# Gated cross-attention with residual, then a normalised sign-weight feed-forward block

A Trainium2 kernel in raw Bass, and a series of changes to it. Each change is traced through the code, then its result is given.

The kernel treats 16 batch rows as eight groups of two, with `G` = 8 and `L` = 7, and overlaps neighbouring groups across the engines. The tensor engine projects, transposes and attends into PSUM banks; the scalar engine evicts most of them and takes the exponential; the vector engine does statistics, residuals and clipping; Pool does small per-row terms and bias adds. Work buffers such as `y_scaled`, `y_biased` and `y_clip` have two slots chosen by `g % 2`, while `x1_sb` and `out_sb` hold all rows. All order between engines comes from counted semaphores: the vector engine clips and adds groups 0 to 4 and 6, Pool does group 5, and the rows of group 7 are finished one by one. The sync queue loads most of the inputs and stores each group of `out_sb` after a count on `out_done` or `pool_out_done`.

## The inputs

The reference program's inputs, by name, type and shape:

~~~text
x: float32 [16, 128, 256]
ctx_1024: float32 [16, 128, 256]
mask_BxS2_bk0: bool [16, 128]
g_xattn: float32 [1]
g_ffn: float32 [1]
L0_xattn_Wq: float32 [256, 256]
L0_xattn_bq: float32 [256]
L0_xattn_Wk: float32 [256, 256]
L0_xattn_bk: float32 [256]
L0_xattn_Wo: float32 [256, 256]
L0_xattn_bo: float32 [256]
L0_ffn_weights: float32 [256, 256]
L0_ffn_scale: float32 [256]
L0_ffn_bias: float32 [256]
~~~

## The kernel

This version passes the check below.

~~~python
from contextlib import ExitStack
import concourse.bass as bass
from concourse import mybir
ALU = mybir.AluOpType
ACT = mybir.ActivationFunctionType
AX = mybir.AxisListType
F32 = mybir.dt.float32
F32R = mybir.dt.float32r
U8 = mybir.dt.uint8
P = 128
WARM_UP = 18
EPS = 1e-5
CLIP = 100.0
MASKED = 3.0e38
CEILING = 1.5e38
def gated_xattn_ffn(nc, x, ctx, mask, g_xattn, g_ffn, wq, bq, wk, bk, wo, bo, w_ffn, scale_ffn, bias_ffn, out):
    B, S, D = x.shape
    assert S == P and ctx.shape[1] == P
    DC = D // P
    GB = 2
    G = B // GB
    T = GB * P
    L = G - 1
    x_rows = x.rearrange("b s d -> s b d")
    ctx_rows = ctx.rearrange("b s d -> s b d")
    out_rows = out.rearrange("b s d -> s b d")
    with ExitStack() as stack:
        def sb(name, shape, dt=F32):
            return stack.enter_context(nc.sbuf_tensor(name, shape, dt))
        def sem(name):
            return stack.enter_context(nc.semaphore(name))
        def bank(name):
            return stack.enter_context(nc.psum_tensor(name, [P, 512], F32))
        xT_bank, cT_bank, k_bank, z_bank = bank("ps_xT"), bank("ps_cT"), bank("ps_K"), bank("ps_Z")
        s_banks, o_bank, f_bank = [bank("ps_S0"), bank("ps_S1")], bank("ps_O"), bank("ps_F")
        by_chunk = lambda b: b[:, :].rearrange("p (c t) -> p c t", c=DC)
        by_row = lambda b: b[:, :].rearrange("p (b d) -> p b d", b=GB)
        ps_xT, ps_cT, ps_K = by_chunk(xT_bank), by_chunk(cT_bank), by_chunk(k_bank)
        ps_Z, ps_O, ps_F = by_row(z_bank), by_row(o_bank), by_row(f_bank)
        ps_wT = by_chunk(f_bank)
        last_O, last_F = [ps_O[:, 0], k_bank[:, 0:D]], [ps_F[:, 0], z_bank[:, 0:D]]
        last_x1T = [ps_xT[:, :, 0:P], ps_cT[:, :, P:2 * P]]
        ps_S = [s[:, 0:P] for s in s_banks]
        ps_PT = [s[:, P:2 * P] for s in s_banks]
        x_sb, ctx_sb = sb("x_sb", [P, B, D]), sb("ctx_sb", [P, B, D])
        xb_sb, x1_sb, out_sb = sb("xb_sb", [P, B, D]), sb("x1_sb", [P, B, D]), sb("out_sb", [P, B, D])
        xn = sb("xn", [P, B, D])
        mask_u8, mask_add = sb("mask_u8", [P, B, P], U8), sb("mask_add", [P, B, P])
        bn_x, bn_1 = sb("bn_x", [P, B, 6]), sb("bn_1", [P, B, 6])
        mv_x, mv_1 = sb("mv_x", [P, B, 2]), sb("mv_1", [P, B, 2])
        ve_x, ve_1 = sb("ve_x", [P, B]), sb("ve_1", [P, B])
        mr_x, nmr_x = sb("mr_x", [P, B]), sb("nmr_x", [P, B])
        rstd_x, rstd_1 = sb("rstd_x", [P, B]), sb("rstd_1", [P, B])
        smin, psum_p, recip_p = sb("smin", [P, B]), sb("psum_p", [P, B]), sb("recip_p", [P, B])
        xT = sb("xT", [P, 2, DC, T])
        cT_hi, cT_lo = sb("cT_hi", [P, 2, DC, T], F32R), sb("cT_lo", [P, 2, DC, T], F32R)
        K_sb = sb("K_sb", [P, 2, DC, T])
        Z_sb = sb("Z_sb", [P, 2, GB, D])
        t_sb, p_sb, PT_sb = sb("t_sb", [P, 2, GB, P]), sb("p_sb", [P, 2, GB, P]), sb("PT_sb", [P, 2, GB, P])
        x1T_hi, x1T_lo = sb("x1T_hi", [P, 2, DC, T], F32R), sb("x1T_lo", [P, 2, DC, T], F32R)
        y_scaled, y_biased, y_clip = (sb(n, [P, 2, GB, D]) for n in ("y_scaled", "y_biased", "y_clip"))
        wq_sb, wk_sb, wo_sb = sb("wq_sb", [P, DC, D]), sb("wk_sb", [P, DC, D]), sb("wo_sb", [P, DC, D])
        wq_neg = sb("wq_neg", [P, DC, D])
        w_sb, w_sign2, w_mid = sb("w_sb", [P, DC, D]), sb("w_sign2", [P, DC, D]), sb("w_mid", [P, DC, D])
        wqk_hi, wqk_lo = sb("wqk_hi", [P, DC, D], F32R), sb("wqk_lo", [P, DC, D], F32R)
        woT_hi, woT_lo = sb("woT_hi", [P, DC, D], F32R), sb("woT_lo", [P, DC, D], F32R)
        wT = sb("wT", [P, DC, D], F32R)
        wq_sum, wq_off, w_sum, w_mean = (sb(n, [P, DC]) for n in ("wq_sum", "wq_off", "w_sum", "w_mean"))
        vec_rows = sb("vec_rows", [2 * DC, P])
        bq_mean, bk_col, u_col = sb("bq_mean", [P, DC]), sb("bk_col", [P, DC]), sb("u_col", [P, DC])
        bo_sb, bo_g = sb("bo_sb", [P, D]), sb("bo_g", [P, D])
        scale_sb, scale_g = sb("scale_sb", [P, D]), sb("scale_g", [P, D])
        bias_sb, bias_g = sb("bias_sb", [P, 1, D]), sb("bias_g", [P, 1, D])
        gates, tanh_g = sb("gates", [P, 2]), sb("tanh_g", [P, 2])
        lim_pos, lim = sb("lim_pos", [P, 1]), sb("lim", [P, 2])
        ident, minus_half = sb("ident", [P, P]), sb("minus_half", [P, GB])
        ps_vec, ps_u = o_bank[:, 0:2 * DC], o_bank[:, 16:16 + DC]
        x_loaded, ctx_loaded = [sem(f"x_loaded{g}") for g in range(G)], [sem(f"ctx_loaded{g}") for g in range(G)]
        wq_loaded, wk_loaded, vecs_loaded, wo_loaded, w_loaded = (
            sem(n) for n in ("wq_loaded", "wk_loaded", "vecs_loaded", "wo_loaded", "w_loaded"))
        gates_loaded, bo_loaded, scale_loaded, bias_loaded, mask_loaded, stored = (
            sem(n) for n in ("gates_loaded", "bo_loaded", "scale_loaded", "bias_loaded", "mask_loaded", "stored"))
        zeroed, ident_ready, half_ready, mask_ready, tanh_ready = (
            sem(n) for n in ("zeroed", "ident_ready", "half_ready", "mask_ready", "tanh_ready"))
        bo_g_ready, affine_ready, lim_pos_ready, lim_ready = (
            sem(n) for n in ("bo_g_ready", "affine_ready", "lim_pos_ready", "lim_ready"))
        wq_sum_ready, ps_vec_ready, bq_ready, bk_ready, wq_off_ready, wq_neg_ready = (
            sem(n) for n in ("wq_sum_ready", "ps_vec_ready", "bq_ready", "bk_ready", "wq_off_ready", "wq_neg_ready"))
        ps_wqk_ready, wqk_hi_ready, wqk_lo_ready, ps_u_ready, u_ready = (
            sem(n) for n in ("ps_wqk_ready", "wqk_hi_ready", "wqk_lo_ready", "ps_u_ready", "u_ready"))
        ps_woT_ready, woT_hi_ready, woT_lo_ready = (sem(n) for n in ("ps_woT_ready", "woT_hi_ready", "woT_lo_ready"))
        sign2_ready, w_sum_ready, w_mean_ready, w_mid_ready, ps_wT_ready, wT_ready = (
            sem(n) for n in ("sign2_ready", "w_sum_ready", "w_mean_ready", "w_mid_ready", "ps_wT_ready", "wT_ready"))
        xT_prod, cT_prod, K_prod, Z_prod, S_prod, PT_prod, O_prod, x1T_prod, F_prod = (
            sem(n) for n in ("xT_prod", "cT_prod", "K_prod", "Z_prod", "S_prod", "PT_prod", "O_prod", "x1T_prod", "F_prod"))
        bn_x_done, mv_x_done, ve_x_done, rstd_x_done, mr_x_done, nmr_x_done, xn_done, xb_done = (
            sem(n) for n in ("bn_x_done", "mv_x_done", "ve_x_done", "rstd_x_done", "mr_x_done", "nmr_x_done", "xn_done",
                             "xb_done"))
        bn_1_done, mv_1_done, ve_1_done, rstd_1_done = (
            sem(n) for n in ("bn_1_done", "mv_1_done", "ve_1_done", "rstd_1_done"))
        xT_done, cT_hi_done, cT_lo_done, K_done, Z_done = (
            sem(n) for n in ("xT_done", "cT_hi_done", "cT_lo_done", "K_done", "Z_done"))
        t_done, p_done, PT_done, recip_done, x1_done = (
            sem(n) for n in ("t_done", "p_done", "PT_done", "recip_done", "x1_done"))
        x1T_hi_done, x1T_lo_done, scaled_done, biased_done, clip_done, out_done, pool_clip_done, pool_out_done, pool_biased_done = (
            sem(n) for n in ("x1T_hi_done", "x1T_lo_done", "scaled_done", "biased_done", "clip_done", "out_done",
                             "pool_clip_done", "pool_out_done", "pool_biased_done"))
        rows = lambda g: slice(g * GB, (g + 1) * GB)
        block = stack.enter_context(nc.Block())
        @block.sync
        def _(sp):
            def load_x(g):
                sp.dma_start(x_sb[:, rows(g), :], x_rows[:, rows(g), :]).then_inc(x_loaded[g], 16)
            def load_ctx(g):
                sp.dma_start(ctx_sb[:, rows(g), :], ctx_rows[:, rows(g), :]).then_inc(ctx_loaded[g], 16)
            sp.dma_start(wq_sb[:], wq.rearrange("(c p) d -> p c d", p=P)).then_inc(wq_loaded, 16)
            load_ctx(0)
            load_x(0)
            load_x(1)
            load_ctx(1)
            sp.dma_start(mask_u8[:], mask.rearrange("(o b) k -> o b k", o=1).to_broadcast([P, B, P])
                         ).then_inc(mask_loaded, 16)
            sp.dma_start(w_sb[:], w_ffn.rearrange("(c p) d -> p c d", p=P)).then_inc(w_loaded, 16)
            sp.dma_start(bo_sb[:], bo.rearrange("(o d) -> o d", o=1).to_broadcast([P, D])).then_inc(bo_loaded, 16)
            sp.dma_start(scale_sb[:], scale_ffn.rearrange("(o d) -> o d", o=1).to_broadcast([P, D])
                         ).then_inc(scale_loaded, 16)
            sp.dma_start(bias_sb[:, 0, :], bias_ffn.rearrange("(o d) -> o d", o=1).to_broadcast([P, D])
                         ).then_inc(bias_loaded, 16)
            for g in range(2, G):
                load_x(g)
                load_ctx(g)
            for g in range(L):
                if g == L - 2:
                    sp.wait_ge(pool_out_done, GB)
                else:
                    sp.wait_ge(out_done, g + 1 if g < L - 2 else g)
                sp.dma_start(out_rows[:, rows(g), :], out_sb[:, rows(g), :]).then_inc(stored, 16)
            for b in range(GB):
                sp.wait_ge(out_done, L - 1 + b + 1)
                sp.dma_start(out_rows[:, L * GB + b, :], out_sb[:, L * GB + b, :]).then_inc(stored, 16)
            sp.wait_ge(stored, 16 * (G + 1))
        @block.scalar
        def _(act):
            act.dma_start(wk_sb[:], wk.rearrange("(c p) d -> p c d", p=P)).then_inc(wk_loaded, 16)
            for k, v in enumerate((bq, bk)):
                act.dma_start(vec_rows[k * DC:(k + 1) * DC, :], v.rearrange("(c p) -> c p", p=P)).then_inc(vecs_loaded, 16)
            act.dma_start(wo_sb[:], wo.rearrange("(c p) d -> p c d", p=P)).then_inc(wo_loaded, 16)
            def evict_cT_hi(g):
                act.wait_ge(cT_prod, g + 1)
                nc.scalar.copy(cT_hi[:, g % 2], ps_cT).then_inc(cT_hi_done, 1)
            def normalise_x(g):
                act.wait_ge(nmr_x_done, g + 1)
                for b in range(GB):
                    r = g * GB + b
                    nc.scalar.activation(xn[:, r], x_sb[:, r], ACT.Identity, scale=rstd_x[:, r:r + 1],
                                         bias=nmr_x[:, r:r + 1]).then_inc(xn_done, 1)
            def evict_xT(g):
                act.wait_ge(xT_prod, g + 1)
                nc.scalar.copy(xT[:, g % 2], ps_xT).then_inc(xT_done, 1)
            def evict_K(g):
                act.wait_ge(K_prod, g + 1)
                for m in range(DC):
                    nc.scalar.activation(K_sb[:, g % 2, m], ps_K[:, m], ACT.Identity, bias=u_col[:, m:m + 1]
                                         ).then_inc(K_done, 1)
            def evict_Z(g):
                act.wait_ge(Z_prod, g + 1)
                nc.scalar.copy(Z_sb[:, g % 2], ps_Z).then_inc(Z_done, 1)
            def exp(g):
                for b in range(GB):
                    r = g * GB + b
                    act.wait_ge(t_done, r + 1)
                    nc.scalar.activation(p_sb[:, g % 2, b], t_sb[:, g % 2, b], ACT.Exp, scale=-1.0,
                                         bias=smin[:, r:r + 1], accum_out=psum_p[:, r:r + 1]).then_inc(p_done, 1)
            def evict_PT(g):
                for b in range(GB):
                    act.wait_ge(PT_prod, GB * g + b + 1)
                    nc.scalar.copy(PT_sb[:, g % 2, b], ps_PT[b]).then_inc(PT_done, 1)
            def evict_x1T_hi(g):
                act.wait_ge(x1T_prod, g + 1)
                nc.scalar.copy(x1T_hi[:, g % 2], ps_xT).then_inc(x1T_hi_done, 1)
            def evict_last_x1T_hi(b):
                act.wait_ge(x1T_prod, L + b + 1)
                nc.scalar.copy(x1T_hi[:, L % 2, :, b * P:(b + 1) * P], last_x1T[b]).then_inc(x1T_hi_done, 1)
            evict_cT_hi(0)
            act.wait_ge(gates_loaded, 32)
            nc.scalar.activation(tanh_g[:], gates[:], ACT.Tanh).then_inc(tanh_ready, 1)
            act.wait_ge(ps_wqk_ready, 1)
            nc.scalar.copy(wqk_hi[:], ps_K).then_inc(wqk_hi_ready, 1)
            act.wait_ge(ps_woT_ready, 1)
            act.wait_ge(tanh_ready, 1)
            nc.scalar.activation(woT_hi[:], by_chunk(z_bank), ACT.Identity, scale=tanh_g[:, 0:1]).then_inc(woT_hi_ready, 1)
            normalise_x(0)
            act.wait_ge(u_ready, 1)
            evict_K(0)
            evict_xT(0)
            evict_Z(0)
            for i in range(G + 1):
                if 1 <= i < G:
                    evict_K(i)
                if 1 <= i < G:
                    evict_x1T_hi(i - 1)
                elif i == G:
                    for b in range(GB):
                        evict_last_x1T_hi(b)
                if i + 1 < G:
                    normalise_x(i + 1)
                if 1 <= i < G:
                    evict_Z(i)
                if i < G:
                    exp(i)
                if i + 1 < G:
                    evict_cT_hi(i + 1)
                if i == 0:
                    act.wait_ge(ps_wT_ready, 1)
                    nc.scalar.copy(wT[:], ps_wT).then_inc(wT_ready, 1)
                if i < G:
                    evict_PT(i)
                if i + 1 < G:
                    evict_xT(i + 1)
        @block.gpsimd
        def _(pool):
            nc.gpsimd.memset(ident[:], 0.0).then_inc(zeroed, 1)
            nc.gpsimd.memset(minus_half[:], -0.5).then_inc(half_ready, 1)
            pool.wait_ge(zeroed, 1)
            nc.gpsimd.affine_select(out=ident[:], in_=ident[:], compare_op=ALU.not_equal, fill=1.0, base=0,
                                    pattern=[[-1, P]], channel_multiplier=1).then_inc(ident_ready, 1)
            for k, v in enumerate((g_xattn, g_ffn)):
                pool.dma_start(gates[:, k:k + 1], v.rearrange("(o d) -> o d", o=1).to_broadcast([P, 1])
                               ).then_inc(gates_loaded, 16)
            def norm_of_x(g):
                pool.wait_ge(mv_x_done, GB * (g + 1))
                nc.gpsimd.tensor_scalar(ve_x[:, rows(g)], mv_x[:, rows(g), 1], EPS, None, ALU.add).then_inc(ve_x_done, 1)
                pool.wait_ge(ve_x_done, g + 1)
                nc.gpsimd.tensor_tensor(rstd_x[:, rows(g)], ve_x[:, rows(g)], minus_half[:], ALU.pow).then_inc(rstd_x_done, 1)
                pool.wait_ge(rstd_x_done, g + 1)
                nc.gpsimd.tensor_tensor(mr_x[:, rows(g)], mv_x[:, rows(g), 0], rstd_x[:, rows(g)], ALU.mult).then_inc(mr_x_done, 1)
                pool.wait_ge(mr_x_done, g + 1)
                nc.gpsimd.tensor_scalar(nmr_x[:, rows(g)], mr_x[:, rows(g)], -1.0, 1.0, ALU.mult, ALU.add
                                        ).then_inc(nmr_x_done, 1)
            def rstd_of_x1(g):
                pool.wait_ge(mv_1_done, GB * (g + 1))
                nc.gpsimd.tensor_scalar(ve_1[:, rows(g)], mv_1[:, rows(g), 1], EPS, None, ALU.add).then_inc(ve_1_done, 1)
                pool.wait_ge(ve_1_done, g + 1)
                nc.gpsimd.tensor_tensor(rstd_1[:, rows(g)], ve_1[:, rows(g)], minus_half[:], ALU.pow).then_inc(rstd_1_done, 1)
            def rstd_of_last_x1(b):
                r = L * GB + b
                pool.wait_ge(mv_1_done, r + 1)
                nc.gpsimd.tensor_scalar(ve_1[:, r:r + 1], mv_1[:, r:r + 1, 1], EPS, None, ALU.add).then_inc(ve_1_done, 1)
                pool.wait_ge(ve_1_done, L + b + 1)
                nc.gpsimd.tensor_tensor(rstd_1[:, r:r + 1], ve_1[:, r:r + 1], minus_half[:, 0:1], ALU.pow
                                        ).then_inc(rstd_1_done, 1)
            def add_last_bias(b):
                pool.wait_ge(scaled_done, GB * L + b + 1)
                nc.gpsimd.tensor_tensor(y_biased[:, L % 2, b], y_scaled[:, L % 2, b], bias_g[:, 0], ALU.add
                                        ).then_inc(pool_biased_done, 1)
            def clip_and_add(g):
                for b in range(GB):
                    pool.wait_ge(biased_done, GB * g + b + 1)
                    nc.gpsimd.tensor_scalar(y_clip[:, g % 2, b], y_biased[:, g % 2, b], lim[:, 0:1], lim[:, 1:2],
                                            ALU.min, ALU.max).then_inc(pool_clip_done, 1)
                for b in range(GB):
                    pool.wait_ge(pool_clip_done, b + 1)
                    nc.gpsimd.tensor_tensor(out_sb[:, GB * g + b], y_clip[:, g % 2, b], x1_sb[:, GB * g + b], ALU.add
                                            ).then_inc(pool_out_done, 1)
            def mask_terms(g):
                nc.gpsimd.tensor_scalar(mask_add[:, rows(g)], mask_u8[:, rows(g)], MASKED, 1.0, ALU.mult, ALU.mult
                                        ).then_inc(mask_ready, 1)
            def add_bo(g):
                for b in range(GB):
                    r = g * GB + b
                    nc.gpsimd.tensor_tensor(xb_sb[:, r], x_sb[:, r], bo_g[:], ALU.add).then_inc(xb_done, 1)
            def add_bias(g):
                for b in range(GB):
                    pool.wait_ge(scaled_done, GB * g + b + 1)
                    nc.gpsimd.tensor_tensor(y_biased[:, g % 2, b], y_scaled[:, g % 2, b], bias_g[:, 0], ALU.add
                                            ).then_inc(biased_done, 1)
            pool.wait_ge(half_ready, 1)
            norm_of_x(0)
            pool.wait_ge(mask_loaded, 16)
            mask_terms(0)
            norm_of_x(1)
            pool.wait_ge(tanh_ready, 1)
            pool.wait_ge(bo_loaded, 16)
            nc.gpsimd.tensor_scalar(bo_g[:], bo_sb[:], tanh_g[:, 0:1], 1.0, ALU.mult, ALU.mult).then_inc(bo_g_ready, 1)
            pool.wait_ge(bo_g_ready, 1)
            add_bo(0)
            pool.wait_ge(scale_loaded, 16)
            nc.gpsimd.tensor_scalar(scale_g[:], scale_sb[:], tanh_g[:, 1:2], 1.0, ALU.mult, ALU.mult
                                    ).then_inc(affine_ready, 1)
            pool.wait_ge(bias_loaded, 16)
            nc.gpsimd.tensor_scalar(bias_g[:, 0], bias_sb[:, 0], tanh_g[:, 1:2], 1.0, ALU.mult, ALU.mult
                                    ).then_inc(affine_ready, 1)
            nc.gpsimd.tensor_scalar(lim_pos[:], tanh_g[:, 1:2], CLIP, 1.0, ALU.mult, ALU.mult).then_inc(lim_pos_ready, 1)
            pool.wait_ge(lim_pos_ready, 1)
            nc.gpsimd.tensor_scalar(lim[:, 0:1], tanh_g[:, 1:2], -CLIP, lim_pos[:], ALU.mult, ALU.max).then_inc(lim_ready, 1)
            nc.gpsimd.tensor_scalar(lim[:, 1:2], tanh_g[:, 1:2], -CLIP, lim_pos[:], ALU.mult, ALU.min).then_inc(lim_ready, 1)
            pool.wait_ge(affine_ready, 2)
            for i in range(G + 1):
                if i >= 2:
                    add_bias(i - 2)
                if 1 <= i < G:
                    rstd_of_x1(i - 1)
                    if i == L:
                        pool.wait_ge(lim_ready, 2)
                        clip_and_add(L - 2)
                elif i == G:
                    for b in range(GB):
                        rstd_of_last_x1(b)
                    add_last_bias(1)
                if i + 1 < G:
                    mask_terms(i + 1)
                    add_bo(i + 1)
                if i + 2 < G:
                    norm_of_x(i + 2)
        @block.vector
        def _(dve):
            def stats_x(g):
                dve.wait_ge(x_loaded[g], 16)
                for b in range(GB):
                    nc.vector.bn_stats(bn_x[:, g * GB + b], x_sb[:, g * GB + b]).then_inc(bn_x_done, 1)
                for b in range(GB):
                    dve.wait_ge(bn_x_done, GB * g + b + 1)
                    nc.vector.bn_aggr(mv_x[:, g * GB + b], bn_x[:, g * GB + b]).then_inc(mv_x_done, 1)
            def stats_x1(g):
                for b in range(GB):
                    dve.wait_ge(x1_done, GB * g + b + 1)
                    nc.vector.bn_stats(bn_1[:, g * GB + b], x1_sb[:, g * GB + b]).then_inc(bn_1_done, 1)
                for b in range(GB):
                    dve.wait_ge(bn_1_done, GB * g + b + 1)
                    nc.vector.bn_aggr(mv_1[:, g * GB + b], bn_1[:, g * GB + b]).then_inc(mv_1_done, 1)
            def split_cT(g):
                dve.wait_ge(cT_hi_done, g + 1)
                nc.vector.tensor_tensor(cT_lo[:, g % 2], ps_cT, cT_hi[:, g % 2].bitcast(F32), ALU.subtract
                                        ).then_inc(cT_lo_done, 1)
            def split_x1T(g):
                dve.wait_ge(x1T_hi_done, g + 1)
                nc.vector.tensor_tensor(x1T_lo[:, g % 2], ps_xT, x1T_hi[:, g % 2].bitcast(F32), ALU.subtract
                                        ).then_inc(x1T_lo_done, 1)
            def mask_and_min(g):
                dve.wait_ge(mask_ready, g + 1)
                for b in range(GB):
                    r = g * GB + b
                    dve.wait_ge(S_prod, r + 1)
                    nc.vector.tensor_tensor_reduce(t_sb[:, g % 2, b], ps_S[b], mask_add[:, r], 1.0, CEILING,
                                                   ALU.add, ALU.min, smin[:, r:r + 1]).then_inc(t_done, 1)
            def residual(g):
                dve.wait_ge(p_done, GB * (g + 1))
                nc.vector.reciprocal(recip_p[:, rows(g)], psum_p[:, rows(g)]).then_inc(recip_done, 1)
                dve.wait_ge(recip_done, g + 1)
                dve.wait_ge(xb_done, GB * (g + 1))
                dve.wait_ge(O_prod, g + 1)
                for b in range(GB):
                    r = g * GB + b
                    nc.vector.scalar_tensor_tensor(out=x1_sb[:, r], in0=ps_O[:, b], scalar=recip_p[:, r:r + 1],
                                                   in1=xb_sb[:, r], op0=ALU.mult, op1=ALU.add).then_inc(x1_done, 1)
            def last_x1(b):
                r = L * GB + b
                dve.wait_ge(p_done, r + 1)
                nc.vector.reciprocal(recip_p[:, r:r + 1], psum_p[:, r:r + 1]).then_inc(recip_done, 1)
                dve.wait_ge(recip_done, L + b + 1)
                dve.wait_ge(xb_done, r + 1)
                dve.wait_ge(O_prod, L + b + 1)
                nc.vector.scalar_tensor_tensor(out=x1_sb[:, r], in0=last_O[b], scalar=recip_p[:, r:r + 1],
                                               in1=xb_sb[:, r], op0=ALU.mult, op1=ALU.add).then_inc(x1_done, 1)
            def stats_last_x1(b):
                r = L * GB + b
                dve.wait_ge(x1_done, r + 1)
                nc.vector.bn_stats(bn_1[:, r], x1_sb[:, r]).then_inc(bn_1_done, 1)
            def aggregate_last_x1(b):
                r = L * GB + b
                dve.wait_ge(bn_1_done, r + 1)
                nc.vector.bn_aggr(mv_1[:, r], bn_1[:, r]).then_inc(mv_1_done, 1)
            def split_last_x1T(b):
                dve.wait_ge(x1T_hi_done, L + b + 1)
                t = slice(b * P, (b + 1) * P)
                nc.vector.tensor_tensor(x1T_lo[:, L % 2, :, t], last_x1T[b], x1T_hi[:, L % 2, :, t].bitcast(F32),
                                        ALU.subtract).then_inc(x1T_lo_done, 1)
            def scale_last_y(b):
                r = L * GB + b
                dve.wait_ge(rstd_1_done, L + b + 1)
                dve.wait_ge(F_prod, L + b + 1)
                nc.vector.scalar_tensor_tensor(out=y_scaled[:, L % 2, b], in0=last_F[b], scalar=rstd_1[:, r:r + 1],
                                               in1=scale_g[:], op0=ALU.mult, op1=ALU.mult).then_inc(scaled_done, 1)
            def clip_and_add_last(b):
                r = L * GB + b
                if b == 0:
                    dve.wait_ge(biased_done, r + 1)
                else:
                    dve.wait_ge(pool_biased_done, 1)
                nc.vector.tensor_scalar(y_clip[:, L % 2, b], y_biased[:, L % 2, b], lim[:, 0:1], lim[:, 1:2],
                                        ALU.min, ALU.max).then_inc(clip_done, 1)
                dve.wait_ge(clip_done, L - 1 + b + 1)
                nc.vector.tensor_tensor(out_sb[:, r], y_clip[:, L % 2, b], x1_sb[:, r], ALU.add).then_inc(out_done, 1)
            def scale_y(g):
                if g == 0:
                    dve.wait_ge(affine_ready, 1)
                dve.wait_ge(rstd_1_done, g + 1)
                dve.wait_ge(F_prod, g + 1)
                for b in range(GB):
                    r = g * GB + b
                    nc.vector.scalar_tensor_tensor(out=y_scaled[:, g % 2, b], in0=ps_F[:, b], scalar=rstd_1[:, r:r + 1],
                                                   in1=scale_g[:], op0=ALU.mult, op1=ALU.mult).then_inc(scaled_done, 1)
            def clip_and_add(g):
                if g == 0:
                    dve.wait_ge(lim_ready, 2)
                dve.wait_ge(biased_done, GB * (g + 1))
                nc.vector.tensor_scalar(y_clip[:, g % 2], y_biased[:, g % 2], lim[:, 0:1], lim[:, 1:2], ALU.min, ALU.max
                                        ).then_inc(clip_done, 1)
                dve.wait_ge(clip_done, g + 1 if g < L - 2 else g)
                nc.vector.tensor_tensor(out_sb[:, rows(g)], y_clip[:, g % 2], x1_sb[:, rows(g)], ALU.add
                                        ).then_inc(out_done, 1)
            dve.wait_ge(wq_loaded, 16)
            nc.vector.tensor_reduce(wq_sum[:], wq_sb[:], AX.X, ALU.add).then_inc(wq_sum_ready, 1)
            dve.wait_ge(ps_vec_ready, 1)
            nc.vector.tensor_scalar(bq_mean[:], ps_vec[:, 0:DC], 1.0 / D, None, ALU.mult).then_inc(bq_ready, 1)
            nc.vector.tensor_copy(bk_col[:], ps_vec[:, DC:2 * DC]).then_inc(bk_ready, 1)
            dve.wait_ge(bq_ready, 1)
            dve.wait_ge(wq_sum_ready, 1)
            nc.vector.scalar_tensor_tensor(out=wq_off[:], in0=wq_sum[:], scalar=1.0 / D, in1=bq_mean[:],
                                           op0=ALU.mult, op1=ALU.subtract).then_inc(wq_off_ready, 1)
            dve.wait_ge(wq_off_ready, 1)
            for c in range(DC):
                nc.vector.tensor_scalar(wq_neg[:, c], wq_sb[:, c], -1.0, wq_off[:, c:c + 1], ALU.mult, ALU.add
                                        ).then_inc(wq_neg_ready, 1)
            split_cT(0)
            stats_x(0)
            dve.wait_ge(wqk_hi_ready, 1)
            nc.vector.tensor_tensor(wqk_lo[:], ps_K, wqk_hi[:].bitcast(F32), ALU.subtract).then_inc(wqk_lo_ready, 1)
            dve.wait_ge(woT_hi_ready, 1)
            nc.vector.scalar_tensor_tensor(out=woT_lo[:], in0=by_chunk(z_bank), scalar=tanh_g[:, 0:1],
                                           in1=woT_hi[:].bitcast(F32), op0=ALU.mult, op1=ALU.subtract
                                           ).then_inc(woT_lo_ready, 1)
            dve.wait_ge(ps_u_ready, 1)
            nc.vector.tensor_copy(u_col[:], ps_u).then_inc(u_ready, 1)
            stats_x(1)
            dve.wait_ge(w_loaded, 16)
            nc.vector.tensor_scalar(w_sign2[:], w_sb[:], 0.0, 2.0, ALU.is_ge, ALU.mult).then_inc(sign2_ready, 1)
            dve.wait_ge(sign2_ready, 1)
            nc.vector.tensor_reduce(w_sum[:], w_sign2[:], AX.X, ALU.add).then_inc(w_sum_ready, 1)
            dve.wait_ge(w_sum_ready, 1)
            nc.vector.tensor_scalar(w_mean[:], w_sum[:], 1.0 / D, None, ALU.mult).then_inc(w_mean_ready, 1)
            dve.wait_ge(w_mean_ready, 1)
            for c in range(DC):
                nc.vector.tensor_scalar(w_mid[:, c], w_sign2[:, c], w_mean[:, c:c + 1], None, ALU.subtract
                                        ).then_inc(w_mid_ready, 1)
            for i in range(G):
                if i >= 1:
                    residual(i - 1)
                    stats_x1(i - 1)
                if i + 2 < G:
                    stats_x(i + 2)
                if i >= 1:
                    split_x1T(i - 1)
                if i < G:
                    mask_and_min(i)
                if 2 <= i < L:
                    clip_and_add(i - 2)
                if i + 1 < G:
                    split_cT(i + 1)
                if i >= 1:
                    scale_y(i - 1)
            for b in range(GB):
                last_x1(b)
            stats_last_x1(0)
            aggregate_last_x1(0)
            stats_last_x1(1)
            split_last_x1T(0)
            aggregate_last_x1(1)
            split_last_x1T(1)
            clip_and_add(L - 1)
            for b in range(GB):
                scale_last_y(b)
            dve.wait_ge(scaled_done, GB * L + 1)
            nc.vector.tensor_tensor(y_biased[:, L % 2, 0], y_scaled[:, L % 2, 0], bias_g[:, 0], ALU.add
                                    ).then_inc(biased_done, 1)
            for b in range(GB):
                clip_and_add_last(b)
        @block.tensor
        def _(pe):
            def transposes(dst, src):
                for b in range(GB):
                    for c in range(DC):
                        last = nc.tensor.transpose(dst[:, c, b * P:(b + 1) * P], src[:, b, c * P:(c + 1) * P], ident[:])
                return last
            def accumulate(dst, pairs):
                for n, (lhsT, rhs) in enumerate(pairs):
                    last = nc.tensor.matmul(dst, lhsT, rhs, start=(n == 0), stop=(n == len(pairs) - 1))
                return last
            def transpose_x(g):
                pe.wait_ge(xn_done, GB * (g + 1))
                if g >= 2:
                    pe.wait_ge(x1T_lo_done, g - 1)
                elif g == 1:
                    pe.wait_ge(xT_done, 1)
                transposes(ps_xT, xn[:, rows(g)]).then_inc(xT_prod, 1)
            def transpose_ctx(g):
                pe.wait_ge(ctx_loaded[g], 16)
                if g >= 1:
                    pe.wait_ge(cT_lo_done, g)
                transposes(ps_cT, ctx_sb[:, rows(g)]).then_inc(cT_prod, 1)
            def transpose_x1(g):
                pe.wait_ge(x1_done, GB * (g + 1))
                pe.wait_ge(xT_done, min(g + 2, G))
                transposes(ps_xT, x1_sb[:, rows(g)]).then_inc(x1T_prod, 1)
            def project_K(g):
                pe.wait_ge(cT_lo_done, g + 1)
                if g >= 1:
                    pe.wait_ge(K_done, DC * g)
                else:
                    pe.wait_ge(wqk_lo_ready, 1)
                for m in range(DC):
                    pairs = []
                    for c in range(DC):
                        w_hi, w_lo = (w[:, c, m * P:(m + 1) * P] for w in (wqk_hi, wqk_lo))
                        pairs += [(w_hi, cT_hi[:, g % 2, c]), (w_hi, cT_lo[:, g % 2, c]), (w_lo, cT_hi[:, g % 2, c])]
                    last = accumulate(ps_K[:, m], pairs)
                last.then_inc(K_prod, 1)
            def project_Z(g, batches=range(GB)):
                pe.wait_ge(cT_lo_done, g + 1)
                if g >= 1:
                    pe.wait_ge(Z_done, g)
                else:
                    pe.wait_ge(woT_lo_ready, 1)
                for b in batches:
                    pairs = []
                    for c in range(DC):
                        c_hi, c_lo = (t[:, g % 2, c, b * P:(b + 1) * P] for t in (cT_hi, cT_lo))
                        pairs += [(c_hi, woT_hi[:, c]), (c_hi, woT_lo[:, c]), (c_lo, woT_hi[:, c])]
                    last = accumulate(ps_Z[:, b], pairs)
                if GB - 1 in batches:
                    last.then_inc(Z_prod, 1)
            def scores(g):
                pe.wait_ge(xT_done, g + 1)
                pe.wait_ge(K_done, DC * (g + 1))
                for b in range(GB):
                    if g >= 1:
                        pe.wait_ge(PT_done, GB * (g - 1) + b + 1)
                    accumulate(ps_S[b], [(xT[:, g % 2, c, b * P:(b + 1) * P], K_sb[:, g % 2, c, b * P:(b + 1) * P])
                                         for c in range(DC)]).then_inc(S_prod, 1)
            def transpose_p(g):
                for b in range(GB):
                    pe.wait_ge(p_done, GB * g + b + 1)
                    nc.tensor.transpose(ps_PT[b], p_sb[:, g % 2, b], ident[:]).then_inc(PT_prod, 1)
            def attend(g):
                pe.wait_ge(Z_done, g + 1)
                if g >= 1:
                    pe.wait_ge(x1_done, GB * g)
                for b in range(GB):
                    pe.wait_ge(PT_done, GB * g + b + 1)
                    last = nc.tensor.matmul(ps_O[:, b], PT_sb[:, g % 2, b], Z_sb[:, g % 2, b], start=True, stop=True)
                last.then_inc(O_prod, 1)
            def ffn(g):
                pe.wait_ge(x1T_lo_done, g + 1)
                if g >= 1:
                    pe.wait_ge(scaled_done, GB * g)
                else:
                    pe.wait_ge(wT_ready, 1)
                for b in range(GB):
                    pairs = []
                    for c in range(DC):
                        pairs += [(t[:, g % 2, c, b * P:(b + 1) * P], wT[:, c]) for t in (x1T_hi, x1T_lo)]
                    last = accumulate(ps_F[:, b], pairs)
                last.then_inc(F_prod, 1)
            def finish_last():
                for b in range(GB):
                    pe.wait_ge(p_done, GB * L + b + 1)
                    nc.tensor.transpose(ps_PT[b], p_sb[:, L % 2, b], ident[:]).then_inc(PT_prod, 1)
                pe.wait_ge(Z_done, G)
                pe.wait_ge(x1_done, GB * L)
                for b in range(GB):
                    pe.wait_ge(PT_done, GB * L + b + 1)
                    nc.tensor.matmul(last_O[b], PT_sb[:, L % 2, b], Z_sb[:, L % 2, b], start=True, stop=True
                                     ).then_inc(O_prod, 1)
                for b in range(GB):
                    pe.wait_ge(x1_done, GB * L + b + 1)
                    if b == 0:
                        pe.wait_ge(x1T_lo_done, L)
                    for c in range(DC):
                        last = nc.tensor.transpose(last_x1T[b][:, c], x1_sb[:, GB * L + b, c * P:(c + 1) * P], ident[:])
                    last.then_inc(x1T_prod, 1)
                pe.wait_ge(scaled_done, GB * L)
                for b in range(GB):
                    pe.wait_ge(x1T_lo_done, L + b + 1)
                    pairs = []
                    for c in range(DC):
                        pairs += [(t[:, L % 2, c, b * P:(b + 1) * P], wT[:, c]) for t in (x1T_hi, x1T_lo)]
                    accumulate(last_F[b], pairs).then_inc(F_prod, 1)
            pe.wait_ge(ident_ready, 1)
            for _ in range(WARM_UP):
                nc.tensor.transpose(f_bank[:, 0:P], ident[:], ident[:])
            pe.wait_ge(vecs_loaded, 32)
            nc.tensor.transpose(ps_vec, vec_rows[:], ident[0:2 * DC, 0:2 * DC]).then_inc(ps_vec_ready, 1)
            transpose_ctx(0)
            pe.wait_ge(wk_loaded, 16)
            pe.wait_ge(wq_neg_ready, DC)
            for m in range(DC):
                last = accumulate(ps_K[:, m], [(wk_sb[:, e, m * P:(m + 1) * P], wq_neg[:, e]) for e in range(DC)])
            last.then_inc(ps_wqk_ready, 1)
            pe.wait_ge(wo_loaded, 16)
            transposes(by_chunk(z_bank), wo_sb).then_inc(ps_woT_ready, 1)
            pe.wait_ge(bk_ready, 1)
            for m in range(DC):
                last = accumulate(ps_u[:, m:m + 1], [(wq_neg[:, e, m * P:(m + 1) * P], bk_col[:, e:e + 1])
                                                     for e in range(DC)])
            last.then_inc(ps_u_ready, 1)
            project_K(0)
            transpose_x(0)
            project_Z(0)
            for i in range(L):
                if i >= 1:
                    project_K(i)
                if i >= 1:
                    transpose_x1(i - 1)
                if i >= 1:
                    project_Z(i)
                scores(i)
                transpose_ctx(i + 1)
                if i >= 1:
                    ffn(i - 1)
                else:
                    pe.wait_ge(w_mid_ready, DC)
                    transposes(ps_wT, w_mid).then_inc(ps_wT_ready, 1)
                transpose_p(i)
                transpose_x(i + 1)
                attend(i)
            project_K(L)
            transpose_x1(L - 1)
            project_Z(L, [0])
            scores(L)
            project_Z(L, [1])
            ffn(L - 1)
            finish_last()
_INS = ['x', 'ctx_1024', 'mask_BxS2_bk0', 'g_xattn', 'g_ffn', 'L0_xattn_Wq', 'L0_xattn_bq', 'L0_xattn_Wk', 'L0_xattn_bk',
        'L0_xattn_Wo', 'L0_xattn_bo', 'L0_ffn_weights', 'L0_ffn_scale', 'L0_ffn_bias']
_OUTS = [((16, 128, 256), 'float32')]
def kernel(**inputs):
    import numpy as _np
    import concourse.bacc as _bacc
    from concourse import mybir as _mybir
    from concourse.bass_utils import run_bass_kernel_spmd as _run
    nc = _bacc.Bacc("TRN2", target_bir_lowering=False, num_devices=1)
    arrays, args = {}, []
    for name in _INS:
        a = _np.ascontiguousarray(inputs[name])
        arrays[f"in_{name}_dram"] = a
        args.append(nc.dram_tensor(f"in_{name}_dram", a.shape, _mybir.dt.from_np(a.dtype), kind="ExternalInput").ap())
    for i, (shape, dtype) in enumerate(_OUTS):
        dt = _mybir.dt.from_np(_np.dtype(dtype))
        args.append(nc.dram_tensor(f"out_{i}_dram", shape, dt, kind="ExternalOutput").ap())
    gated_xattn_ffn(nc, *args)
    r = _run(nc, [arrays], core_ids=[0])
    got = tuple(r.results[0][f"out_{i}_dram"] for i in range(len(_OUTS)))
    return got[0]
~~~

## The check

Each version is built for the chip and then run in the instruction-level simulator with its race detector on. The run must end, and the outputs must be finite and agree with the reference within bounds. A version can fail by a data race (a PSUM bank conflict among them), a semaphore race, a deadlock, NaN or inf, wrong values, a read of memory that it has not written, or a refusal by the build. The simulator fills memory that was never written with NaN and refuses most reads of bytes that still belong to an earlier tile.

## Change 1, to the kernel above

~~~diff
--- before.py
+++ after.py
@@ -406,7 +406,7 @@
                 dve.wait_ge(biased_done, GB * (g + 1))
                 nc.vector.tensor_scalar(y_clip[:, g % 2], y_biased[:, g % 2], lim[:, 0:1], lim[:, 1:2], ALU.min, ALU.max
                                         ).then_inc(clip_done, 1)
-                dve.wait_ge(clip_done, g + 1 if g < L - 2 else g)
+                dve.wait_ge(clip_done, g + 1)
                 nc.vector.tensor_tensor(out_sb[:, rows(g)], y_clip[:, g % 2], x1_sb[:, rows(g)], ALU.add
                                         ).then_inc(out_done, 1)
             dve.wait_ge(wq_loaded, 16)
@@ -453,7 +453,7 @@
                     split_x1T(i - 1)
                 if i < G:
                     mask_and_min(i)
-                if 2 <= i < L:
+                if i >= 2:
                     clip_and_add(i - 2)
                 if i + 1 < G:
                     split_cT(i + 1)
~~~

The vector engine's loop now runs `clip_and_add(i - 2)` for every `i >= 2`, and that function waits for `clip_done` at `g + 1` for all groups. Two things are to be checked: whether the vector and Pool writes to `y_clip` and to group `L - 2` of `out_sb` are ordered, and whether each count awaited on `clip_done` and `out_done` stands for the operation its waiter needs.

With `L` = 7, the vector loop now calls `clip_and_add(5)` at `i` = 7, while Pool still calls `clip_and_add(L - 2)` at `i == L`. Both write `y_clip[:, 1]` and rows 10 and 11 of `out_sb`. The vector clip starts after `dve.wait_ge(biased_done, GB * (g + 1))`, a count of 12 that Pool's `add_bias(5)` reaches first thing in its trip 7. Pool then runs `rstd_of_x1(6)`, whose `mv_1_done` count of 14 the vector engine raised before its own clip, and only then clips. Each engine is tied to the other up to a point ahead of the other's clip, so the two writes to slot 1 of `y_clip` have no order. That is a data race.

The counts are wrong as well. Groups 0 to 5 raise `out_done` to 6, so the store of group 6, which awaits 6, passes on group 5's add. `clip_and_add_last(0)` awaits `clip_done` at 7, already reached by group 6's clip. Both follow the group 5 clips of both engines, so the race on `y_clip` is met first.

Verdict: it fails with a data race.

Result: the version failed with a data race.

~~~text
RaceCondition: Single-core race (core 0)
WRITE(y_clip) without proper synchronization with prior op WRITE(y_clip) which is Pool instruction #99, but this WRITE is only synchronized with Pool instructions through #96.
Prior Instruction I-454 :  PL TensorScalarPtr wait:S[biased_done]>=11 out=[dt.float32@y_clip_set+512:[[1024, 128], [1, 256]]] in=[dt.float32@y_biased_set+512:[[1024, 128], [1, 256]], dt.float32@lim_set:[[2, 128], [1, 1]], dt.float32@lim_set+1:[[2, 128], [1, 1]]] op0=AluOpType.min reverse0=False op1=AluOpType.max reverse1=False apply_transpose=False is_tensor_scalar_addr=False is_scalar_tensor_tensor=False is_tensor_tensor_scan=False negate_second_output=False  update:S[pool_clip_done]++1
[cut]
~~~

## Change 2, to the kernel above

~~~diff
--- before.py
+++ after.py
@@ -88,6 +88,7 @@
             sem(n) for n in ("wq_sum_ready", "ps_vec_ready", "bq_ready", "bk_ready", "wq_off_ready", "wq_neg_ready"))
         ps_wqk_ready, wqk_hi_ready, wqk_lo_ready, ps_u_ready, u_ready = (
             sem(n) for n in ("ps_wqk_ready", "wqk_hi_ready", "wqk_lo_ready", "ps_u_ready", "u_ready"))
+        ps_K0_ready = sem("ps_K0_ready")
         ps_woT_ready, woT_hi_ready, woT_lo_ready = (sem(n) for n in ("ps_woT_ready", "woT_hi_ready", "woT_lo_ready"))
         sign2_ready, w_sum_ready, w_mean_ready, w_mid_ready, ps_wT_ready, wT_ready = (
             sem(n) for n in ("sign2_ready", "w_sum_ready", "w_mean_ready", "w_mid_ready", "ps_wT_ready", "wT_ready"))
@@ -114,14 +115,17 @@
             def load_ctx(g):
                 sp.dma_start(ctx_sb[:, rows(g), :], ctx_rows[:, rows(g), :]).then_inc(ctx_loaded[g], 16)
             sp.dma_start(wq_sb[:], wq.rearrange("(c p) d -> p c d", p=P)).then_inc(wq_loaded, 16)
+            sp.dma_start(wk_sb[:], wk.rearrange("(c p) d -> p c d", p=P)).then_inc(wk_loaded, 16)
             load_ctx(0)
             load_x(0)
-            load_x(1)
             load_ctx(1)
             sp.dma_start(mask_u8[:], mask.rearrange("(o b) k -> o b k", o=1).to_broadcast([P, B, P])
                          ).then_inc(mask_loaded, 16)
+            load_x(1)
+            sp.dma_start(bo_sb[:], bo.rearrange("(o d) -> o d", o=1).to_broadcast([P, D])).then_inc(bo_loaded, 16)
             sp.dma_start(w_sb[:], w_ffn.rearrange("(c p) d -> p c d", p=P)).then_inc(w_loaded, 16)
-            sp.dma_start(bo_sb[:], bo.rearrange("(o d) -> o d", o=1).to_broadcast([P, D])).then_inc(bo_loaded, 16)
+            load_x(2)
+            load_ctx(2)
             sp.dma_start(scale_sb[:], scale_ffn.rearrange("(o d) -> o d", o=1).to_broadcast([P, D])
                          ).then_inc(scale_loaded, 16)
             sp.dma_start(bias_sb[:, 0, :], bias_ffn.rearrange("(o d) -> o d", o=1).to_broadcast([P, D])
~~~

The sync queue's loads are reordered, transfers of `wk_sb` and of group 2 of `x` and `ctx` are added to it, and a semaphore `ps_K0_ready` is declared. Two things are to be checked: whether all writes to `wk_sb` have landed when `wk_loaded` reaches 16, and whether all writes to group 2 of `x_sb` and `ctx_sb` have landed when `x_loaded[2]` and `ctx_loaded[2]` reach 16.

`wk_sb` is written by the sync queue's second transfer and by the scalar queue's first, `act.dma_start(wk_sb[:], ...)`. Neither queue has a wait ahead of it, so both are in flight at the start. Each carries `then_inc(wk_loaded, 16)`, 32 in all, and the tensor engine continues at `pe.wait_ge(wk_loaded, 16)`. The Trainium skill's page on DMA bandwidth and descriptors says that transfers are ordered only by a waited completion semaphore, and that two in flight on one semaphore can fill each other's count. Eight engines done with both transfers give 16 while the other eight have landed nothing. The two writes to `wk_sb` are unordered: a data race, and a chip could feed the matmul missing rows.

Group 2 has the same fault. `load_x(2)` and `load_ctx(2)` are issued early and again by `for g in range(2, G)`, so `x_loaded[2]` and `ctx_loaded[2]` go to 32 against waits of 16, and one queue does not order its writes either. These transfers stand behind the weights in the queue, so `wk_sb` is met first.

Verdict: it fails with a data race.

Result: the version failed with a data race.

~~~text
RaceCondition: Single-core race (core 0)
WRITE(wk_sb) without proper synchronization with prior op WRITE(wk_sb) that updates wk_loaded to 16, but this WRITE only waited on wk_loaded >= 0. Both are SDMA packets (numbered per (queue, engine) ring, over the whole run, in the order their producers registered them): prior is packets on HWDGE queue of Activation (qActDynamicHW) engines 0,1,2,3,4,5,6,7,8,9,10,11,12,13,14,15 (#0 on engine 0); current is packets on HWDGE queue of SP (qSPDynamicHW) engines 0,1,2,3,4,5,6,7,8,9,10,11,12,13,14,15 (#1 on engine 0): different DMA queues, and nothing but a waited semaphore orders packets across queu [cut]
[cut]
~~~

## Change 3, to the kernel above

~~~diff
--- before.py
+++ after.py
@@ -561,24 +561,31 @@
                         pairs += [(t[:, g % 2, c, b * P:(b + 1) * P], wT[:, c]) for t in (x1T_hi, x1T_lo)]
                     last = accumulate(ps_F[:, b], pairs)
                 last.then_inc(F_prod, 1)
+            def fill(dst, n):
+                for _ in range(n):
+                    nc.tensor.matmul(dst, ident[:], ident[:], start=True, stop=True)
             def finish_last():
+                fill(last_O[1][:, 0:P], 2)
                 for b in range(GB):
                     pe.wait_ge(p_done, GB * L + b + 1)
                     nc.tensor.transpose(ps_PT[b], p_sb[:, L % 2, b], ident[:]).then_inc(PT_prod, 1)
                 pe.wait_ge(Z_done, G)
                 pe.wait_ge(x1_done, GB * L)
+                fill(last_O[0][:, 0:P], 1)
                 for b in range(GB):
                     pe.wait_ge(PT_done, GB * L + b + 1)
                     nc.tensor.matmul(last_O[b], PT_sb[:, L % 2, b], Z_sb[:, L % 2, b], start=True, stop=True
                                      ).then_inc(O_prod, 1)
                 for b in range(GB):
-                    pe.wait_ge(x1_done, GB * L + b + 1)
                     if b == 0:
                         pe.wait_ge(x1T_lo_done, L)
+                        fill(last_x1T[0][:, 0], 2)
+                    pe.wait_ge(x1_done, GB * L + b + 1)
                     for c in range(DC):
                         last = nc.tensor.transpose(last_x1T[b][:, c], x1_sb[:, GB * L + b, c * P:(c + 1) * P], ident[:])
                     last.then_inc(x1T_prod, 1)
                 pe.wait_ge(scaled_done, GB * L)
+                fill(last_F[0][:, 0:P], 3)
                 for b in range(GB):
                     pe.wait_ge(x1T_lo_done, L + b + 1)
                     pairs = []
~~~

A helper `fill` issues extra identity matmuls into four PSUM destinations in `finish_last`, and the wait on `x1_done` moves below one of them. Two things are to be checked: whether every earlier reader of `k_bank` and `o_bank` has finished before the fills of `last_O`, and whether the reads of `ps_xT` and `ps_F` have finished before the fills of `last_x1T[0]` and `last_F[0]`.

`last_O[1]` is `k_bank[:, 0:D]`. After set-up reads that `project_K(0)` awaited, the scalar engine reads that bank in `evict_K`, two increments of `K_done` per group, 16 over eight groups. `scores(L)` awaits `DC * (g + 1)` = 16 before `finish_last` begins, so the first fill meets no reader. `last_O[0]` lies in `o_bank`, whose last earlier reader is `residual(6)` on the vector engine. It raises `x1_done` to 14, and `pe.wait_ge(x1_done, GB * L)` stands above that fill.

The fill of `last_x1T[0]` follows `pe.wait_ge(x1T_lo_done, L)`. The seventh increment is `split_x1T(6)`, which itself waited for the scalar copy through `x1T_hi_done` at 7, so both reads of `ps_xT` are over. This fill reads `ident`, and the moved `x1_done` wait still precedes the transposes that read `x1_sb`. The fill of `last_F[0]` follows `scaled_done` at 14, after `scale_y(6)` read both halves of `ps_F`. The fills carry no increments. Real matmuls with `start=True`, or transposes, overwrite all four destinations before `O_prod`, `x1T_prod` or `F_prod` releases a reader.

Verdict: it passes the check.

Result: the version passed the check.

## Change 4, to the kernel above

~~~diff
--- before.py
+++ after.py
@@ -129,12 +129,11 @@
             for g in range(2, G):
                 load_x(g)
                 load_ctx(g)
-            for g in range(L):
-                if g == L - 2:
-                    sp.wait_ge(pool_out_done, GB)
-                else:
-                    sp.wait_ge(out_done, g + 1 if g < L - 2 else g)
+            for g in range(L - 1):
+                sp.wait_ge(out_done, g + 1)
                 sp.dma_start(out_rows[:, rows(g), :], out_sb[:, rows(g), :]).then_inc(stored, 16)
+            sp.wait_ge(pool_out_done, GB)
+            sp.dma_start(out_rows[:, rows(L - 1), :], out_sb[:, rows(L - 1), :]).then_inc(stored, 16)
             for b in range(GB):
                 sp.wait_ge(out_done, L - 1 + b + 1)
                 sp.dma_start(out_rows[:, L * GB + b, :], out_sb[:, L * GB + b, :]).then_inc(stored, 16)
~~~

The sync queue now stores groups 0 to `L - 2` after `out_done` reaches `g + 1`, and group `L - 1` after `pool_out_done` reaches `GB`. Two things are to be checked: whether Pool's writes to group `L - 2` of `out_sb` are complete when `out_done` reaches `L - 1`, and whether the vector engine's writes to group `L - 1` are complete before its store.

With `L` = 7, Pool writes group 5 of `out_sb` in its trip `i == L`. The vector engine adds groups 0 to 4, raising `out_done` to 5, then group 6 after its loop, raising it to 6. The store of group 5 awaits 6, so it follows the vector add of group 6. That call began by awaiting `biased_done` at 14, and Pool makes those 14 increments, the last two in `add_bias(6)` at `i` = 8, after its group 5 adds. The Trainium skill's GPSIMD page says that a core starts an instruction once its share of the one before is finished, and that completion needs all eight cores. Pool's group 5 rows are therefore in SBUF when `out_done` is 6.

The store of group 6 awaits `pool_out_done` at 2, which counts group 5. The sync program has by then passed `sp.wait_ge(out_done, g + 1)` with `g` = 5, and the sixth increment sits on the vector add of group 6. The last rows await 7 and 8, and nine stores give `stored` the 144 it awaits.

Verdict: it passes the check.

Result: the version passed the check.

## Change 5, on top of change 4

~~~diff
--- before.py
+++ after.py
@@ -102,9 +102,9 @@
             sem(n) for n in ("xT_done", "cT_hi_done", "cT_lo_done", "K_done", "Z_done"))
         t_done, p_done, PT_done, recip_done, x1_done = (
             sem(n) for n in ("t_done", "p_done", "PT_done", "recip_done", "x1_done"))
-        x1T_hi_done, x1T_lo_done, scaled_done, biased_done, clip_done, out_done, pool_clip_done, pool_out_done, pool_biased_done = (
+        x1T_hi_done, x1T_lo_done, scaled_done, biased_done, clip_done, out_done, pool_clip_done, pool_out_done = (
             sem(n) for n in ("x1T_hi_done", "x1T_lo_done", "scaled_done", "biased_done", "clip_done", "out_done",
-                             "pool_clip_done", "pool_out_done", "pool_biased_done"))
+                             "pool_clip_done", "pool_out_done"))
         rows = lambda g: slice(g * GB, (g + 1) * GB)
         block = stack.enter_context(nc.Block())
         @block.sync
@@ -248,10 +248,6 @@
                 pool.wait_ge(ve_1_done, L + b + 1)
                 nc.gpsimd.tensor_tensor(rstd_1[:, r:r + 1], ve_1[:, r:r + 1], minus_half[:, 0:1], ALU.pow
                                         ).then_inc(rstd_1_done, 1)
-            def add_last_bias(b):
-                pool.wait_ge(scaled_done, GB * L + b + 1)
-                nc.gpsimd.tensor_tensor(y_biased[:, L % 2, b], y_scaled[:, L % 2, b], bias_g[:, 0], ALU.add
-                                        ).then_inc(pool_biased_done, 1)
             def clip_and_add(g):
                 for b in range(GB):
                     pool.wait_ge(biased_done, GB * g + b + 1)
@@ -299,13 +295,11 @@
                     add_bias(i - 2)
                 if 1 <= i < G:
                     rstd_of_x1(i - 1)
-                    if i == L:
-                        pool.wait_ge(lim_ready, 2)
-                        clip_and_add(L - 2)
                 elif i == G:
                     for b in range(GB):
                         rstd_of_last_x1(b)
-                    add_last_bias(1)
+                    pool.wait_ge(lim_ready, 2)
+                    clip_and_add(L - 1)
                 if i + 1 < G:
                     mask_terms(i + 1)
                     add_bo(i + 1)
@@ -361,12 +355,8 @@
                 dve.wait_ge(O_prod, L + b + 1)
                 nc.vector.scalar_tensor_tensor(out=x1_sb[:, r], in0=last_O[b], scalar=recip_p[:, r:r + 1],
                                                in1=xb_sb[:, r], op0=ALU.mult, op1=ALU.add).then_inc(x1_done, 1)
-            def stats_last_x1(b):
-                r = L * GB + b
                 dve.wait_ge(x1_done, r + 1)
                 nc.vector.bn_stats(bn_1[:, r], x1_sb[:, r]).then_inc(bn_1_done, 1)
-            def aggregate_last_x1(b):
-                r = L * GB + b
                 dve.wait_ge(bn_1_done, r + 1)
                 nc.vector.bn_aggr(mv_1[:, r], bn_1[:, r]).then_inc(mv_1_done, 1)
             def split_last_x1T(b):
@@ -374,18 +364,16 @@
                 t = slice(b * P, (b + 1) * P)
                 nc.vector.tensor_tensor(x1T_lo[:, L % 2, :, t], last_x1T[b], x1T_hi[:, L % 2, :, t].bitcast(F32),
                                         ALU.subtract).then_inc(x1T_lo_done, 1)
-            def scale_last_y(b):
+            def last_y(b):
                 r = L * GB + b
                 dve.wait_ge(rstd_1_done, L + b + 1)
                 dve.wait_ge(F_prod, L + b + 1)
                 nc.vector.scalar_tensor_tensor(out=y_scaled[:, L % 2, b], in0=last_F[b], scalar=rstd_1[:, r:r + 1],
                                                in1=scale_g[:], op0=ALU.mult, op1=ALU.mult).then_inc(scaled_done, 1)
-            def clip_and_add_last(b):
-                r = L * GB + b
-                if b == 0:
-                    dve.wait_ge(biased_done, r + 1)
-                else:
-                    dve.wait_ge(pool_biased_done, 1)
+                dve.wait_ge(scaled_done, r + 1)
+                nc.vector.tensor_tensor(y_biased[:, L % 2, b], y_scaled[:, L % 2, b], bias_g[:, 0], ALU.add
+                                        ).then_inc(biased_done, 1)
+                dve.wait_ge(biased_done, r + 1)
                 nc.vector.tensor_scalar(y_clip[:, L % 2, b], y_biased[:, L % 2, b], lim[:, 0:1], lim[:, 1:2],
                                         ALU.min, ALU.max).then_inc(clip_done, 1)
                 dve.wait_ge(clip_done, L - 1 + b + 1)
@@ -405,7 +393,7 @@
                 dve.wait_ge(biased_done, GB * (g + 1))
                 nc.vector.tensor_scalar(y_clip[:, g % 2], y_biased[:, g % 2], lim[:, 0:1], lim[:, 1:2], ALU.min, ALU.max
                                         ).then_inc(clip_done, 1)
-                dve.wait_ge(clip_done, g + 1 if g < L - 2 else g)
+                dve.wait_ge(clip_done, g + 1)
                 nc.vector.tensor_tensor(out_sb[:, rows(g)], y_clip[:, g % 2], x1_sb[:, rows(g)], ALU.add
                                         ).then_inc(out_done, 1)
             dve.wait_ge(wq_loaded, 16)
@@ -452,7 +440,7 @@
                     split_x1T(i - 1)
                 if i < G:
                     mask_and_min(i)
-                if 2 <= i < L:
+                if i >= 2:
                     clip_and_add(i - 2)
                 if i + 1 < G:
                     split_cT(i + 1)
@@ -460,20 +448,10 @@
                     scale_y(i - 1)
             for b in range(GB):
                 last_x1(b)
-            stats_last_x1(0)
-            aggregate_last_x1(0)
-            stats_last_x1(1)
-            split_last_x1T(0)
-            aggregate_last_x1(1)
-            split_last_x1T(1)
-            clip_and_add(L - 1)
             for b in range(GB):
-                scale_last_y(b)
-            dve.wait_ge(scaled_done, GB * L + 1)
-            nc.vector.tensor_tensor(y_biased[:, L % 2, 0], y_scaled[:, L % 2, 0], bias_g[:, 0], ALU.add
-                                    ).then_inc(biased_done, 1)
+                split_last_x1T(b)
             for b in range(GB):
-                clip_and_add_last(b)
+                last_y(b)
         @block.tensor
         def _(pe):
             def transposes(dst, src):
~~~

Pool's `clip_and_add` moves from group `L - 2` to group `L - 1`, the vector engine takes group `L - 2`, and the last group's steps are merged into `last_x1` and `last_y`. Two things are to be checked: whether `biased_done`, incremented by both engines, reaches each awaited count only through the intended additions, and whether `y_clip` slots and `out_sb` groups are handed over in order.

Pool's `add_bias(0)` to `add_bias(6)` raise `biased_done` to 14, and `last_y` adds one for each of rows 14 and 15. Pool's `clip_and_add(6)` awaits 13 and 14; `last_y` awaits 15 and 16. `last_y(0)` opens with `dve.wait_ge(rstd_1_done, L + b + 1)`, a count of 8 that Pool raises in `rstd_of_last_x1(0)`, behind `add_bias(6)` on cores that take instructions in order. The count is 14 before the vector engine adds to it, so each awaited value comes from its own additions.

Slot 0 of `y_clip` goes from the vector engine's group 4 to Pool's group 6. Pool arrives past `mv_1_done` at 16, raised in `last_x1(1)` after the vector loop, while group 4 was clipped and added in trip 6. Slot 1 stays with the vector engine for groups 5 and 7. `clip_done` runs 1 to 6 in the loop, then 7 and 8, the values awaited. `out_done` reaches 6 with group 5, `pool_out_done` reaches 2 with group 6, and the last rows make 7 and 8, which are the counts that the stores await.

Verdict: it passes the check.

Result: the version passed the check.

## Change 6, on top of change 5

~~~diff
--- before.py
+++ after.py
@@ -129,11 +129,12 @@
             for g in range(2, G):
                 load_x(g)
                 load_ctx(g)
-            for g in range(L - 1):
-                sp.wait_ge(out_done, g + 1)
+            for g in range(L):
+                if g == L - 2:
+                    sp.wait_ge(pool_out_done, GB)
+                else:
+                    sp.wait_ge(out_done, g + 1 if g < L - 2 else g)
                 sp.dma_start(out_rows[:, rows(g), :], out_sb[:, rows(g), :]).then_inc(stored, 16)
-            sp.wait_ge(pool_out_done, GB)
-            sp.dma_start(out_rows[:, rows(L - 1), :], out_sb[:, rows(L - 1), :]).then_inc(stored, 16)
             for b in range(GB):
                 sp.wait_ge(out_done, L - 1 + b + 1)
                 sp.dma_start(out_rows[:, L * GB + b, :], out_sb[:, L * GB + b, :]).then_inc(stored, 16)
@@ -590,16 +591,21 @@
                     transpose_x1(i - 1)
                 if i >= 1:
                     project_Z(i)
-                scores(i)
-                transpose_ctx(i + 1)
+                if i < G:
+                    scores(i)
+                if i + 1 < G:
+                    transpose_ctx(i + 1)
                 if i >= 1:
                     ffn(i - 1)
                 else:
                     pe.wait_ge(w_mid_ready, DC)
                     transposes(ps_wT, w_mid).then_inc(ps_wT_ready, 1)
-                transpose_p(i)
-                transpose_x(i + 1)
-                attend(i)
+                if i < G:
+                    transpose_p(i)
+                if i + 1 < G:
+                    transpose_x(i + 1)
+                if i < G:
+                    attend(i)
             project_K(L)
             transpose_x1(L - 1)
             project_Z(L, [0])
~~~

The sync queue stores group `L - 2` after `pool_out_done` reaches `GB` and group `L - 1` after `out_done` reaches `g`, and the tensor engine's loop gains bounds on `i`. Two things are to be checked: whether the vector engine's writes to group `L - 2` of `out_sb` precede its store, and whether Pool's writes to group `L - 1` precede its store.

In the version it starts from, the vector engine writes group 5 of `out_sb` and Pool writes group 6. Store 5 now awaits `pool_out_done` at 2, the second of Pool's group 6 adds. Pool reaches those adds only past `rstd_of_last_x1(1)`, which awaits `mv_1_done` at 16. The vector engine raises that in `last_x1(1)`, after its loop, whereas `clip_and_add(5)` runs in trip 7 ahead of `scale_y(6)`. The vector engine takes its ops in order, and here many vector ops, with waits on their own completions, lie between. Group 5 is written before its store.

Store 6 takes the other branch, `out_done` at `g` = 6, which group 5's add reaches. Ahead of it in the sync program stands `sp.wait_ge(pool_out_done, GB)`, and the second increment there is on Pool's last add of group 6, so that group is complete too. The last rows await 7 and 8, made by `last_y`. The tensor loop runs `i` from 0 to 6, so `i < G` and `i + 1 < G` hold on every trip and its instructions keep their order.

Verdict: it passes the check.

Result: the version passed the check.

## Change 7, to the kernel above

~~~diff
--- before.py
+++ after.py
@@ -300,13 +300,11 @@
                     add_bias(i - 2)
                 if 1 <= i < G:
                     rstd_of_x1(i - 1)
-                    if i == L:
-                        pool.wait_ge(lim_ready, 2)
-                        clip_and_add(L - 2)
                 elif i == G:
                     for b in range(GB):
                         rstd_of_last_x1(b)
-                    add_last_bias(1)
+                    pool.wait_ge(lim_ready, 2)
+                    clip_and_add(L - 1)
                 if i + 1 < G:
                     mask_terms(i + 1)
                     add_bo(i + 1)
~~~

Pool's `clip_and_add(L - 2)` at `i == L` is removed, and at `i == G` the call `add_last_bias(1)` is replaced by a wait on `lim_ready` and `clip_and_add(L - 1)`. Two things are to be checked: whether groups `L - 2` and `L - 1` of `out_sb` are each written, in order, before their stores, and whether `pool_biased_done` reaches the count that `clip_and_add_last(1)` awaits.

With `L` = 7, Pool now clips group 6 into `y_clip[:, 0]` at `i == G`, and the vector engine calls `clip_and_add(L - 1)` after its loop, writing the same slot. The vector clip awaits `biased_done` at 14, which `add_bias(6)` reaches at the start of Pool's trip 8. Pool's clip comes after `rstd_of_last_x1(1)`, which awaits `mv_1_done` at 16, raised by `aggregate_last_x1(1)`. On the vector engine `split_last_x1T(1)` and then the clip follow that aggregate. Pool's remaining waits, `lim_ready` at 2 and `biased_done` at 13, are met by its own increments. The two writes to slot 0 are unordered: a data race. Group 5 also loses its writer, since the vector loop covers groups 0 to 4, yet Pool's group 6 adds release its store.

`pool_biased_done` stays at 0, because the call that raised it is removed, so `dve.wait_ge(pool_biased_done, 1)` would block for good. That wait follows the vector clip of group 6, and store 5 needs Pool adds that follow Pool's clips. The race on `y_clip` is met before either.

Verdict: it fails with a data race.

Result: the version failed with a data race.

~~~text
RaceCondition: Single-core race (core 0)
WRITE(y_clip) without proper synchronization with prior op WRITE(y_clip) which is DVE instruction #177, but this WRITE is only synchronized with DVE instructions through #175.
Prior Instruction I-807 : DVE TensorScalarPtr wait:S[biased_done]>=14 out=[dt.float32@y_clip_set:[[1024, 128], [1, 512]]] in=[dt.float32@y_biased_set:[[1024, 128], [1, 512]], dt.float32@lim_set:[[2, 128], [1, 1]], dt.float32@lim_set+1:[[2, 128], [1, 1]]] op0=AluOpType.min reverse0=False op1=AluOpType.max reverse1=False apply_transpose=False is_tensor_scalar_addr=False is_scalar_tensor_tensor=False is_tensor_tensor_scan=False negate_second_output=False  update:S[clip_done]++1
[cut]
~~~
